# A change to a kernel

A Trainium2 kernel in Tile. Each change is traced through the code before it is run; then its result is given, and at the end why.

## The inputs

From the reference program:

~~~python
kernel_name = 'mk_adj_resnorm_d2_adj_1024_38a92d'
def setup_inputs(seed: int = 0):
    np.random.seed(seed)
    _w = jnp.asarray
    def _rec_inputs():
        import jax
        import jax.numpy as jnp
        _gk = jax.random.key(seed)
        x = -0.0003929 + 0.9999 * jax.random.normal(jax.random.fold_in(_gk, 1), (32, 512, 1024), jnp.float32)
        _w = (1.0 + jnp.arange(512, dtype=jnp.float32)) ** -0.5
        _w = _w / _w.mean()
        _pij = jnp.clip(0.0625 * _w[:, None] * _w[None, :], 0.0, 1.0)
        _a = jax.random.uniform(jax.random.fold_in(_gk, 2), (512, 512)) < _pij
        _a = jnp.logical_or(_a, jnp.swapaxes(_a, -1, -2))
        _a = jnp.logical_or(_a, jnp.eye(512, dtype=bool))
        _af = _a.astype(jnp.float32)
        _af = _af * jax.random.uniform(jax.random.fold_in(_gk, 3), (512, 512), jnp.float32, 0.05, 0.198159)
        adj = _af
        return x, adj
    x, adj = _rec_inputs()
    def _L0_gnn_setup():
        import jax, jax.numpy as jnp
        import numpy as np
        NEG_SLOPE = 0.01
        key = jax.random.key(seed)
        k1, k2, k3, k4, k5 = jax.random.split(key, 5)
        B, C, N, O = (32, 512, 1024, 512)
        x = jax.random.normal(k1, (B, C, N), dtype=jnp.float32)
        wq = jax.random.normal(k2, (C,), dtype=jnp.float32) * (1.0 / np.sqrt(C))
        wk = jax.random.normal(k3, (C,), dtype=jnp.float32) * (1.0 / np.sqrt(C))
        wm = jax.random.normal(k4, (O, C), dtype=jnp.float32) * (1.0 / np.sqrt(C))
        bm = jax.random.normal(k5, (O,), dtype=jnp.float32) * 0.01
        return {'x': x, 'wq': wq, 'wk': wk, 'wm': wm, 'bm': bm}
    _L0_gnn_all = _L0_gnn_setup()
    _L0_gnn_in = {k: v for k, v in _L0_gnn_all.items() if k in ('wq', 'wk', 'bm', )}
    del _L0_gnn_all
    def _L1_gnn_setup():
        import jax, jax.numpy as jnp
        import numpy as np
        DIM = 199
        K_HOP = 3
        def _khop_support(n, k):
            A = np.eye(n, dtype=np.float64)
            idx = np.arange(n)
            A[idx, (idx + 1) % n] = 1.0
            A[(idx + 1) % n, idx] = 1.0
            S = np.linalg.matrix_power(A, k)
            return (S > 0).astype(np.float32)
        key = jax.random.key(seed)
        kx, kk = jax.random.split(key)
        batch, n, f = (256, DIM, 1024)
        x = jax.random.normal(kx, (batch, n, f), dtype=jnp.float32)
        support = jnp.asarray(_khop_support(n, K_HOP))
        limit = float(np.sqrt(6.0 / (n + n)))
        kernel = jax.random.uniform(kk, (n, n), minval=-limit, maxval=limit, dtype=jnp.float32)
        bias = jnp.zeros((f,), dtype=jnp.float32)
        return {'x': x, 'support': support, 'kernel': kernel, 'bias': bias}
    _L1_gnn_all = _L1_gnn_setup()
    _L1_gnn_in = {k: v for k, v in _L1_gnn_all.items() if k in ('bias', )}
    del _L1_gnn_all
    return {
        "x": x,
        "adj": adj,
        "L0_gnn_wq": _L0_gnn_in["wq"],
        "L0_gnn_wk": _L0_gnn_in["wk"],
        "L0_gnn_bm": _L0_gnn_in["bm"],
        "L1_gnn_bias": _L1_gnn_in["bias"],
    }
~~~

## The kernel

This version passes the check below.

~~~python
from contextlib import ExitStack
import concourse.bass as bass
import concourse.tile as tile
from concourse import mybir
from concourse.masks import make_identity
from concourse._compat import with_exitstack
F32 = mybir.dt.float32
BF16 = mybir.dt.bfloat16
I8 = mybir.dt.int8
U32 = mybir.dt.uint32
AF = mybir.ActivationFunctionType
ALU = mybir.AluOpType
AX = mybir.AxisListType
NEG_SLOPE = 0.01
EPS = 1e-5
TINY = 2.0**-126
FAR = -1e30
@with_exitstack
def gat_gcn_resnorm_kernel(
    ctx: ExitStack,
    tc: tile.TileContext,
    x: bass.AP,
    adj: bass.AP,
    wq: bass.AP,
    wk: bass.AP,
    bm: bass.AP,
    bias: bass.AP,
    out: bass.AP,
):
    nc = tc.nc
    P = 128
    B, C, N = x.shape
    CT = C // P
    NT = N // P
    H = 512
    NH = N // H
    CE = C // 2 + 1
    ZW = C + 2
    G = P // 2
    RH = 60
    R = 2 * RH
    NB = N // R + 1
    LAST = N - (NB - 1) * R
    TL = 48
    NS = 2 * ((NB - 1) * RH + TL)
    const = ctx.enter_context(tc.tile_pool(name="const", bufs=1))
    xpool = ctx.enter_context(tc.tile_pool(name="xpool", bufs=12))
    tpool = ctx.enter_context(tc.tile_pool(name="tpool", bufs=2))
    ypool = ctx.enter_context(tc.tile_pool(name="ypool", bufs=4))
    vpool = ctx.enter_context(tc.tile_pool(name="vpool", bufs=4))
    junk = ctx.enter_context(tc.tile_pool(name="junk", bufs=1))
    small = ctx.enter_context(tc.tile_pool(name="small", bufs=3))
    ps_mm = ctx.enter_context(tc.tile_pool(name="ps_mm", bufs=3, space=bass.MemoryType.PSUM))
    ps_t = ctx.enter_context(tc.tile_pool(name="ps_t", bufs=1, space=bass.MemoryType.PSUM))
    dram = ctx.enter_context(tc.tile_pool(name="dram", bufs=1, space=bass.MemoryType.DRAM))
    ident = const.tile([P, P], F32, name="ident")
    make_identity(nc, ident)
    mhalf = const.tile([P, 1], F32, name="mhalf")
    nc.vector.memset(mhalf, -0.5)
    adj_sb = const.tile([P, CT, C], F32, name="adj_sb")
    nc.sync.dma_start(out=adj_sb, in_=adj.rearrange("(r p) c -> p r c", p=P))
    wq_sb = const.tile([P, CT], F32, name="wq_sb")
    nc.scalar.dma_start(out=wq_sb, in_=wq.rearrange("(t p) -> p t", p=P))
    wk_sb = const.tile([P, CT], F32, name="wk_sb")
    nc.scalar.dma_start(out=wk_sb, in_=wk.rearrange("(t p) -> p t", p=P))
    bm_sb = const.tile([P, CT], F32, name="bm_sb")
    nc.scalar.dma_start(out=bm_sb, in_=bm.rearrange("(t p) -> p t", p=P))
    bias_bc = const.tile([P, N], F32, name="bias_bc")
    nc.scalar.dma_start(out=bias_bc, in_=bias.partition_broadcast(P))
    tri = const.tile([P, 2, G], F32, name="tri")
    nc.vector.memset(tri, 1.0)
    for half in range(2):
        p0 = half * G
        nc.gpsimd.affine_select(
            out=tri[p0 : p0 + G, 0, :], in_=tri[p0 : p0 + G, 0, :], pattern=[[-2, G]],
            compare_op=ALU.is_ge, fill=0.0, base=half * RH, channel_multiplier=1,
        )
        nc.gpsimd.affine_select(
            out=tri[p0 : p0 + G, 1, :], in_=tri[p0 : p0 + G, 1, :], pattern=[[2, G]],
            compare_op=ALU.is_ge, fill=0.0, base=-2 - half * RH, channel_multiplier=-1,
        )
    nc.vector.memset(tri[:, :, 0:1], 1.0)
    for row, i in ((0, 0), (G, 1)):
        nc.vector.memset(tri[row : row + 1, i, :], 1.0)
        nc.vector.memset(tri[row : row + 1, 1 - i, :], 0.0)
    el = const.tile([P, 2], F32, name="el")
    nc.vector.memset(el[:, 0:1], 1.0)
    nc.vector.memset(el[:, 1:2], NEG_SLOPE)
    nc.vector.memset(el[0:1, :], 0.0)
    nc.vector.memset(el[G : G + 1, :], 0.0)
    nel = const.tile([P, 2], F32, name="nel")
    nc.vector.tensor_scalar(nel, el, -1.0, None, ALU.mult)
    first = const.tile([P, 2 * N - P], BF16, name="first")
    nc.vector.memset(first, TINY)
    nc.gpsimd.affine_select(
        out=first, in_=first, pattern=[[-1, 2 * N - P]], compare_op=ALU.is_ge,
        fill=0.0, base=N - P - 1, channel_multiplier=1,
    )
    zrow = const.tile([P, NT, ZW], F32, name="zrow")
    zs = const.tile([P, NB, ZW], F32, name="zs")
    nc.vector.memset(zs, 0.0)
    nc.vector.memset(zs[:, :, 0:1], FAR)
    nc.vector.memset(zs[:, :, C + 1 : ZW], 1.0)
    for row in (0, G):
        nc.vector.memset(zs[row : row + 1, :, C + 1 : ZW], 0.0)
    xs = {}
    def load(b, ct):
        xt = xpool.tile([P, N], F32, name=f"x_{b}_{ct}", tag="x")
        nc.sync.dma_start(out=xt, in_=x[b, ct * P : (ct + 1) * P, :])
        xs.setdefault(b, []).append(xt)
    for b in range(3):
        for ct in range(CT):
            load(b, ct)
    tdb = [dram.tile([3 * NS, ZW], F32, name=f"td{i}", tag=f"td{i}") for i in range(2)]
    for td in tdb:
        nc.sync.dma_start(
            out=td.rearrange("(s u) c -> s u c", u=3)[N:NS, 0, :], in_=zs[P + N - NS : P, 0, :]
        )
        odd = td.rearrange("(s w u) c -> s w (u c)", w=2, u=3)
        for r in range(0, NS // 2, P):
            n = min(P, NS // 2 - r)
            nc.sync.dma_start(
                out=odd[r : r + n, 1, ZW : 3 * ZW],
                in_=zs[0:n, 0:2, :].rearrange("p j c -> p (j c)"),
            )
    wmT = const.tile([P, CT, ZW], F32, name="wmT")
    for ct in range(CT):
        pt = ps_mm.tile([P, C], F32, name=f"pt_{ct}", tag="mm")
        for ot in range(CT):
            nc.tensor.transpose(
                pt[:, ot * P : (ot + 1) * P], adj_sb[:, ot, ct * P : (ct + 1) * P], ident
            )
        if ct % 2:
            nc.scalar.copy(wmT[:, ct, 1 : C + 1], pt)
        else:
            nc.vector.tensor_copy(wmT[:, ct, 1 : C + 1], pt)
    nc.vector.tensor_copy(wmT[:, :, 0], wq_sb)
    nc.vector.tensor_copy(wmT[:, :, C + 1], wk_sb)
    w1 = adj_sb
    nc.vector.tensor_tensor(w1, adj_sb, adj_sb, ALU.mult)
    for ct in range(CT):
        nc.vector.tensor_tensor(
            w1[:, ct, ct * P : (ct + 1) * P], w1[:, ct, ct * P : (ct + 1) * P], ident, ALU.add
        )
    lo, hi = slice(0, H), slice(H, N)
    nc.vector.tensor_tensor(bias_bc[:, hi], bias_bc[:, hi], bias_bc[:, lo], ALU.subtract)
    C2 = C // 2
    ws = const.tile([P, 3, CT // 2, C2], F32, name="ws")
    a11, a12 = w1[:, 0 : CT // 2, 0:C2], w1[:, CT // 2 : CT, 0:C2]
    a21, a22 = w1[:, 0 : CT // 2, C2:C], w1[:, CT // 2 : CT, C2:C]
    nc.vector.tensor_tensor(ws[:, 0], a21, a22, ALU.add)
    nc.vector.tensor_tensor(ws[:, 1], ws[:, 0], a11, ALU.subtract)
    nc.vector.tensor_tensor(ws[:, 2], a12, ws[:, 1], ALU.subtract)
    nc.vector.tensor_tensor(a21, a11, a21, ALU.subtract)
    quarters = {
        "A11": a11, "A12": a12, "A22": a22,
        "S1": ws[:, 0], "S2": ws[:, 1], "S3": a21, "S4": ws[:, 2],
    }
    lq = const.tile([P, 2 * NB * G], F32, name="lq")
    lw = lq.rearrange("p (k g) -> p k g", g=G)
    rows = const.tile([P, NT, 3 * ZW], F32, name="rows")
    room = {
        ("T1", 0): (5, 2), ("T2", 0): (5, 0), ("T2", 1): (5, 1),
        ("T1", 1): (6, 0), ("T3", 1): (6, 2), ("T3", 0): (6, 1),
        ("T4", 0): (7, 0), ("T4", 1): (7, 2),
    }
    info = {}
    ys = {}
    vs = {}
    ranks = {}
    due = {}
    us = {}
    ops = {}
    zps = {}
    tabs = {}
    tds = {}
    mixes = {}
    bws = {}
    qbs = {}
    tops = {}
    def project(b, nt, part):
        xb = xs[b]
        if part == 0:
            zps[b, nt] = ps_mm.tile([P, 2, H], F32, name=f"zp_{b}_{nt}", tag="mm")
        zp = zps[b, nt]
        for ct in range(part * CT // 2, (part + 1) * CT // 2):
            for h in range(2):
                nc.tensor.matmul(
                    zp[:, h, 0:CE],
                    xb[ct][:, nt * P : (nt + 1) * P],
                    wmT[:, ct, h * CE : (h + 1) * CE],
                    start=(ct == 0),
                    stop=(ct == CT - 1),
                )
        if part == 1:
            nc.scalar.copy(
                zrow[:, nt, :].rearrange("p (h c) -> p h c", h=2), zps.pop((b, nt))[:, :, 0:CE]
            )
    def peak(b):
        tops[b] = small.tile([P, 1], F32, name=f"q8_{b}", tag="q8")
        nc.vector.tensor_reduce(tops[b], zrow[:, :, 0], AX.X, ALU.max)
    def spread(b, to="lq"):
        pool, tag = (ps_mm, "mm") if to == "v" else (ps_t, "t")
        qb = pool.tile([P, N], F32, name=f"qb_{b}", tag=tag)
        for nt in range(NT):
            nc.tensor.transpose(
                qb[:, nt * P : (nt + 1) * P], zrow[:, nt, 0:1].to_broadcast([P, P]), ident
            )
        mx = ps_mm.tile([P, N], F32, name=f"mx_{b}", tag="mm")
        nc.tensor.transpose(mx[:, 0:P], tops.pop(b).to_broadcast([P, P]), ident)
        qmax = small.tile([P, 1], F32, name=f"qmax_{b}", tag="qmax")
        bw = small.tile([P, 2], F32, name=f"bw_{b}", tag="bw")
        nc.vector.tensor_reduce(qmax, mx[:, 0:P], AX.X, ALU.max)
        nc.vector.tensor_scalar(bw, nel, qmax, None, ALU.mult)
        if to == "v":
            qs = vpool.tile([P, N], F32, name=f"qs_{b}", tag="v")
            nc.scalar.copy(qs, qb)
            qb = qs
        elif to == "lq":
            qs = lq[:, 0:N]
            nc.scalar.copy(qs, qb)
        else:
            qs = qb
        kc = small.tile([P, NT], F32, name=f"kc_{b}", tag="kc")
        nc.vector.tensor_copy(kc, zrow[:, :, C + 1])
        nc.vector.memset(zrow[:, :, C + 1], 1.0)
        td = tdb[b % 2]
        rank = small.tile([P, NT], F32, name=f"rank_{b}", tag="rank")
        ranki = small.tile([P, NT], U32, name=f"ranki_{b}", tag="ranki")
        sgn = small.tile([P, NT], F32, name=f"sgn_{b}", tag="sgn")
        ranks[b] = (rank, ranki)
        tds[b] = td
        bws[b] = bw
        info[b] = (qs, kc, sgn, qmax)
        qbs[b] = qb
    def place(b, nt):
        rank, ranki = ranks[b]
        qs = qbs[b]
        o = N - P - nt * P
        lt = junk.tile([P, N], I8, name=f"lt_{b}_{nt}", tag="lt")
        nc.vector.scalar_tensor_tensor(
            lt, qs, zrow[:, nt, 0:1], first[:, o : o + N],
            ALU.subtract, ALU.is_lt, accum_out=rank[:, nt : nt + 1],
        )
        nc.vector.tensor_scalar(ranki[:, nt : nt + 1], rank[:, nt : nt + 1], 3.0, None, ALU.mult)
    def send(b, nt):
        td, ranki = tds[b], ranks[b][1]
        sc = nc.gpsimd.indirect_dma_start(
            out=td[:, :],
            out_offset=bass.IndirectOffsetOnAxis(ap=ranki[:, nt : nt + 1], axis=0),
            in_=zrow[:, nt, :],
            in_offset=None,
            bounds_check=3 * N - 3,
            oob_is_err=False,
        )
        tc.declare_no_dep(sc.ins, group=f"sc_{b}", reason="ranks are distinct")
        tc.add_to_no_dep_group(f"sc_{b}", sc.ins)
    def order(b, nt):
        place(b, nt)
        send(b, nt)
    def count(b, nt):
        qs, kc, sgn, qmax = info[b]
        sg = junk.tile([P, N], I8, name=f"sg_{b}_{nt}", tag="sg")
        nc.scalar.activation(
            sg, qs, AF.Sign, bias=kc[:, nt : nt + 1], accum_out=sgn[:, nt : nt + 1]
        )
    def share(b):
        qs, kc, sgn, qmax = info[b]
        half = small.tile([P, NT], U32, name=f"half_{b}", tag="half")
        nc.vector.tensor_scalar(half, sgn, -0.25, 0.25 * N - 0.25, ALU.mult, ALU.add)
        idx = small.tile([P, NT], U32, name=f"idx_{b}", tag="idx")
        nc.vector.tensor_scalar(idx, half, 2.0, None, ALU.mult)
        t = small.tile([P, 2, NT], F32, name=f"tk_{b}", tag="tk")
        nc.vector.tensor_scalar(t[:, 0, :], kc, qmax, 0.0, ALU.add, ALU.min)
        nc.vector.tensor_scalar(t[:, 1, :], kc, qmax, 0.0, ALU.add, ALU.max)
        tl = small.tile([P, NT], F32, name=f"tl_{b}", tag="tl")
        nc.vector.scalar_tensor_tensor(tl, t[:, 0, :], NEG_SLOPE, t[:, 1, :], ALU.mult, ALU.add)
        ac = small.tile([P, NT, 3], F32, name=f"ac_{b}", tag="ac")
        nc.scalar.activation(ac[:, :, 1], t[:, 0, :], AF.Exp, scale=1.0 - NEG_SLOPE)
        nc.scalar.activation(ac[:, :, 2], t[:, 1, :], AF.Exp, scale=NEG_SLOPE - 1.0)
        info[b] = (idx, ac, kc, tl)
    def fetch(b):
        zd = tds[b].rearrange("(s u) c -> s u c", u=3)
        full = zd[0 : (NB - 1) * R, 0, :].rearrange("(j q p) c -> q p j c", q=2, p=RH)
        for half in range(2):
            r = (NB - 1) * R + half * RH
            n = min(RH, N - r)
            nc.sync.dma_start(
                out=zs[half * G + 1 : half * G + 1 + n, NB - 1, :], in_=zd[r : r + n, 0, :]
            )
        for j0, j1 in ((0, 2), (NB - 2, NB - 1), (2, NB - 2)):
            for half in range(2):
                nc.sync.dma_start(
                    out=zs[half * G + 1 : half * G + 1 + RH, j0:j1, :],
                    in_=full[half, :, j0:j1, :],
                )
    def weigh(b, part):
        bw = bws[b]
        if part == 0:
            w = small.tile([P, 2, NB], F32, name=f"w_{b}", tag="w")
            tabs[b] = w
        w = tabs[b]
        some = ((NB - 2, NB), (0, 2)) if part == 0 else ((0, NB - 2), (2, NB))
        for i, (j0, j1) in enumerate(some):
            nc.scalar.activation(
                w[:, i, j0:j1], zs[:, j0:j1, 0], AF.Exp,
                bias=bw[:, i : i + 1], scale=el[:, i : i + 1],
            )
        for i, (j0, j1) in enumerate(some):
            if part == 1:
                j0, j1 = max(j0, 1), min(j1, NB - 1)
            k = j0 - 1 if i == 0 else NB - 1 + j0
            nc.vector.tensor_tensor(
                lw[:, k : k + j1 - j0],
                tri[:, i, :].unsqueeze(1).to_broadcast([P, j1 - j0, G]),
                w[:, i, j0:j1].unsqueeze(2).to_broadcast([P, j1 - j0, G]),
                ALU.mult,
            )
        if part == 1:
            ends = w.rearrange("p i j -> p (i j)")[:, 0 : 2 * NB : 2 * NB - 1]
            nc.vector.tensor_tensor(
                lw[:, 2 * NB - 2 :], tri, ends.unsqueeze(2).to_broadcast([P, 2, G]), ALU.mult
            )
    def table(b, step, by=nc.gpsimd, pool=ps_t):
        td = tds[b].rearrange("(s w u) c -> s w u c", w=2, u=3)
        tp = pool.tile([P, 2, H], F32, name=f"tp_{b}_{step}", tag="t" if pool is ps_t else "mm")
        js = (NB - 1 - step, step)
        ks = (js[0] - 1 if js[0] else 2 * NB - 2, 2 * NB - 1 if js[1] == NB - 1 else NB - 1 + js[1])
        for h in range(2):
            for i, j in enumerate(js):
                nc.tensor.matmul(
                    tp[i * G : (i + 1) * G, h, 0:CE], lw[:, ks[i], :],
                    zs[:, j, h * CE : (h + 1) * CE], start=True, stop=True,
                )
        ts = tpool.tile([P, ZW], F32, name=f"ts_{b}_{step}", tag="ts")
        nc.scalar.copy(ts.rearrange("p (h c) -> p h c", h=2), tp[:, :, 0:CE])
        for i, j in enumerate(js):
            to = j - 1 + 2 * i
            if 0 <= to < NB and i == 0:
                by.tensor_copy(zs[0:1, to, 1:ZW], ts[0:1, 1:ZW])
            elif 0 <= to < NB:
                nc.scalar.copy(zs[G : G + 1, to, 1:ZW], ts[G : G + 1, 1:ZW])
        for i, j in enumerate(js):
            n = RH if j < NB - 1 else TL
            nc.sync.dma_start(
                out=td[j * RH : j * RH + n, 0, 1 + i, :], in_=ts[i * G + 1 : i * G + 1 + n, :]
            )
    def pick(b, mt):
        idx = info[b][0]
        nc.gpsimd.indirect_dma_start(
            out=rows[:, mt, :],
            out_offset=None,
            in_=tds[b].rearrange("(s u) c -> s (u c)", u=3),
            in_offset=bass.IndirectOffsetOnAxis(ap=idx[:, mt : mt + 1], axis=0),
            bounds_check=N,
            oob_is_err=False,
        )
    def own(b, k0=0, k1=NT):
        idx, ac, kc, tl = info[b]
        if k0 == 0:
            g = rows.rearrange("p k (u c) -> p k u c", u=3)
            ra = small.tile([P, NT, 3], F32, name=f"ra_{b}", tag="ra")
            mixes[b] = (g, ra)
        g, ra = mixes[b]
        n, ks = k1 - k0, slice(k0, k1)
        t = small.tile([P, NT], F32, name=f"s_{b}_{k0}", tag="s")[:, 0:n]
        nc.vector.tensor_tensor(t, g[:, ks, 0, 0], kc[:, ks], ALU.add)
        nc.vector.scalar_tensor_tensor(t, t, NEG_SLOPE, t, ALU.mult, ALU.max)
        nc.vector.tensor_tensor(t, t, tl[:, ks], ALU.subtract)
        nc.scalar.activation(ac[:, ks, 0], t, AF.Exp)
    def norm(b, k0=0, k1=NT):
        idx, ac, kc, tl = info[b]
        g, ra = mixes[b]
        n, ks = k1 - k0, slice(k0, k1)
        den = small.tile([P, NT], F32, name=f"den_{b}_{k0}", tag="den")[:, 0:n]
        nc.vector.tensor_tensor(ra[:, ks], g[:, ks, :, C + 1], ac[:, ks], ALU.mult)
        nc.vector.tensor_reduce(den, ra[:, ks], AX.X, ALU.add)
        nc.vector.reciprocal(den, den)
        nc.vector.tensor_tensor(
            ra[:, ks], ac[:, ks], den.unsqueeze(2).to_broadcast([P, n, 3]), ALU.mult
        )
    def shares(b, k0=0, k1=NT):
        own(b, k0, k1)
        norm(b, k0, k1)
    def scale(b, some):
        g, ra = mixes[b]
        for k in some:
            u = g[:, k, 1, 1 : C + 1]
            nc.scalar.activation(u, u, AF.Copy, scale=ra[:, k, 1:2])
    def gain(b, some):
        g, ra = mixes[b]
        for k in some:
            u = g[:, k, 1, 1 : C + 1]
            for i in (2, 0):
                nc.vector.scalar_tensor_tensor(
                    u, g[:, k, i, 1 : C + 1], ra[:, k, i : i + 1], u, ALU.mult, ALU.add
                )
            us.setdefault(b, []).append(u)
    def stats(key, t):
        who = "_".join(str(i) for i in key)
        st = small.tile([P, NH, 6], F32, name=f"st_{who}", tag="st")
        for h in range(NH):
            nc.vector.bn_stats(st[:, h, :], t[:, h * H : (h + 1) * H])
        mv = small.tile([P, 2], F32, name=f"mv_{who}", tag="mv")
        nc.vector.bn_aggr(mv, st)
        due[key] = [t, mv]
    def root(*key):
        mv = due[key][1]
        rs = small.tile([P, 1], F32, name="rs_" + "_".join(str(i) for i in key), tag="rs")
        nc.gpsimd.tensor_scalar(rs, mv[:, 1:2], EPS, None, ALU.add)
        nc.gpsimd.tensor_tensor(rs, rs, mhalf, ALU.pow)
        due[key].append(rs)
    def shift(*key):
        t, mv, rs = due[key]
        nb = small.tile([P, 1], F32, name="nb_" + "_".join(str(i) for i in key), tag="nb")
        nc.vector.scalar_tensor_tensor(nb, mv[:, 0:1], -1.0, rs, ALU.mult, ALU.mult)
        due[key].append(nb)
    def apply(*key, by=None):
        t, mv, rs, nb = due.pop(key)
        if by is None:
            nc.scalar.activation(t, t, AF.Identity, bias=nb, scale=rs)
        else:
            by.tensor_scalar(t, t, rs, nb, ALU.mult, ALU.add)
    def turn(b, ot):
        ub = us[b]
        op = ps_mm.tile([P, N], F32, name=f"op_{b}_{ot}", tag="mm")
        for mt in range(NT):
            nc.tensor.transpose(
                op[:, mt * P : (mt + 1) * P], ub[mt][:, ot * P : (ot + 1) * P], ident
            )
        t = ypool.tile([P, N], F32, name=f"y_{b}_{ot}", tag="y")
        nc.scalar.activation(t, op, AF.Relu, bias=bm_sb[:, ot : ot + 1])
        ys.setdefault(b, []).append(t)
    def join(b, ot):
        if ot > 0:
            shift(0, b, ot - 1)
        t = ys[b][ot]
        nc.vector.tensor_tensor(t, t, xs[b][ot], ALU.add)
        stats((0, b, ot), t)
        if ot > 0:
            apply(0, b, ot - 1)
    def sums(b, *some):
        yt = ys[b]
        for name, a in some:
            k, u = room[name, a]
            t = rows[:, k, u * ZW : u * ZW + H]
            t1, t2 = [rows[:, k, u * ZW : u * ZW + H] for k, u in (room["T1", a], room["T2", a])]
            y1, y2 = yt[a], yt[CT // 2 + a]
            of, less = {
                "T1": (y1[:, hi], y1[:, lo]), "T2": (y2[:, hi], t1),
                "T3": (y2[:, hi], y1[:, hi]), "T4": (y2[:, lo], t2),
            }[name]
            (nc.gpsimd if a and name != "T1" else nc.vector).tensor_tensor(t, of, less, ALU.subtract)
    def layer1(b):
        yt = ys[b]
        def part(name, a):
            if name[0] == "Y":
                return yt[(CT // 2) * (name[1] == "2") + a][:, lo if name[2] == "1" else hi]
            k, u = room[name, a]
            return rows[:, k, u * ZW : u * ZW + H]
        def make(w, y, m):
            if m == 0 or b == B - 1:
                ops[b, w] = ps_mm.tile([P, 2, H], F32, name=f"o{w}_{b}_{m}", tag="mm")
            for a in range(CT // 2):
                nc.tensor.matmul(
                    ops[b, w][:, m, :], quarters[w][:, a, m * P : (m + 1) * P], part(y, a),
                    start=(a == 0), stop=(a == CT // 2 - 1),
                )
        def read(mt, half, w, m, *of):
            if (b, mt) not in vs:
                vs[b, mt] = vpool.tile([P, N], F32, name=f"v_{b}_{mt}", tag="v")
            x0 = ops[b, w][:, m, :] if w else vs[b, mt][:, half]
            x1 = bias_bc[:, half] if not of else vs[b, of[0]][:, of[1]]
            nc.vector.tensor_tensor(vs[b, mt][:, half], x0, x1, ALU.add)
        mul, get = [], {}
        for w, y in (
            ("A11", "Y11"), ("S1", "T1"), ("S2", "T2"), ("S3", "T3"),
            ("S4", "Y22"), ("A22", "T4"), ("A12", "Y21"),
        ):
            for m in range(2):
                mul.append(lambda w=w, y=y, m=m: make(w, y, m))
        for m in range(2):
            u, v = m, 2 + m
            for name, what in (
                ("c1", (u, lo, "A11", m)),
                ("c5", (v, hi, "S1", m)),
                ("u2", (u, hi, "S2", m, u, lo)),
                ("u3", (v, lo, "S3", m, u, hi)),
                ("u4", (u, hi, None, m, v, hi)),
                ("12", (u, hi, "S4", m, u, hi)),
                ("22", (v, hi, None, m, v, lo)),
                ("21", (v, lo, "A22", m, v, lo)),
                ("11", (u, lo, "A12", m, u, lo)),
            ):
                get[name, m] = lambda what=what: read(*what)
        def reads(*names):
            for name in names:
                for m in range(2):
                    get[name, m]()
        return mul, get, reads
    def stats1(b, mt):
        stats((1, b, mt), vs[b, mt])
        root(1, b, mt)
    def store(b, mt):
        nc.sync.dma_start(out=out[b, mt * P : (mt + 1) * P, :], in_=vs.pop((b, mt)))
    def rest(b, after):
        mul, get, reads = layer1(b)
        names = (("c1",), ("c5",), ("u2",), ("u3", "u4"), ("12", "22"), ("21",), ("11",))
        sums(b, ("T1", 0), ("T1", 1), ("T2", 0), ("T3", 0), ("T4", 0))
        for i in range(len(mul)):
            mul[i]()
            if i == 3:
                sums(b, ("T2", 1), ("T3", 1), ("T4", 1))
            for name in names[i // 2]:
                if b == B - 1:
                    get[name, i % 2]()
                elif i % 2:
                    reads(name)
            after(i)
    def last(b, late):
        halves = []
        def after(i):
            mt = 1
            if i == 0:
                late(b - 1)
            if i == 11:
                for mt in (2, 3):
                    stats1(b, mt)
                mt = 1
                st = small.tile([P, NH, 6], F32, name=f"st_1_{b}_{mt}", tag="st")
                nc.vector.bn_stats(st[:, 1, :], vs[b, mt][:, hi])
                halves.append(st)
                for mt in (2, 3):
                    shift(1, b, mt)
                    apply(1, b, mt)
                    store(b, mt)
            if i == 12:
                stats1(b, 0)
                shift(1, b, 0)
                apply(1, b, 0)
                store(b, 0)
        rest(b, after)
        t, st = vs[b, 1], halves[0]
        nc.vector.bn_stats(st[:, 0, :], t[:, lo])
        mv = small.tile([P, 2], F32, name=f"mv_1_{b}_1", tag="mv")
        nc.vector.bn_aggr(mv, st)
        due[1, b, 1] = [t, mv]
        root(1, b, 1)
        shift(1, b, 1)
        t, mv, rs, nb = due.pop((1, b, 1))
        nc.scalar.activation(t[:, lo], t[:, lo], AF.Identity, bias=nb, scale=rs)
        nc.vector.tensor_scalar(t[:, hi], t[:, hi], rs, nb, ALU.mult, ALU.add)
        for some in (lo, hi):
            nc.sync.dma_start(out=out[b, P : 2 * P, some], in_=t[:, some])
    def phase(s, mid, new, step=None, done=0):
        mul, get, reads = layer1(s)
        def rank(*some):
            for nt in some:
                if nt >= done:
                    place(new, nt)
                    if not done:
                        count(new, nt)
                if nt < 3:
                    send(new, nt)
        if step is not None:
            table(mid, step, pool=ps_mm)
        mul[0]()
        mul[1]()
        sums(s, ("T2", 1), ("T3", 1), ("T4", 1))
        rank(0, 1, 2)
        mul[2]()
        mul[3]()
        get["c1", 0]()
        rank(3)
        get["c1", 1]()
        rank(4, 5)
        for mt in range(5):
            pick(mid, mt)
        reads("c5")
        mul[4]()
        mul[5]()
        pick(mid, 5)
        rank(6)
        get["u2", 0]()
        rank(7)
        get["u2", 1]()
        send(new, 3)
        send(new, 4)
        mul[6]()
        mul[7]()
        pick(mid, 6)
        for nt in range(5, NT):
            send(new, nt)
        reads("u3", "u4")
        mul[8]()
        mul[9]()
        reads("12", "22")
        mul[10]()
        mul[11]()
        pick(mid, 7)
        fetch(new)
        reads("21")
        mul[12]()
        mul[13]()
        shares(mid, 0, NT // 2)
        scale(mid, range(NT // 2))
        reads("11")
        gain(mid, range(NT // 2))
    def begin():
        for z in range(NT):
            project(0, z, 0)
            project(0, z, 1)
        peak(0)
        spread(0, "v")
        for nt in range(NT):
            order(0, nt)
        fetch(0)
        for z in range(NT):
            if z == NT - 2:
                weigh(0, 0)
            if z == NT - 1:
                weigh(0, 1)
            project(1, z, 0)
            if z == NT - 1:
                table(0, 0)
            project(1, z, 1)
            count(0, z)
        table(0, 1)
        share(0)
        peak(1)
        spread(1, "v")
        for z in range(NT):
            step = 2 * z + 2
            for nt in range(2 * z, 2 * z + 2):
                if nt < NT:
                    place(1, nt)
            project(2, z, 0)
            if step < NB:
                table(0, step)
            if z < NT // 2:
                send(1, 2 * z)
            project(2, z, 1)
            if step + 1 < NB:
                table(0, step + 1)
            if z < NT // 2:
                send(1, 2 * z + 1)
            if z == NT // 2 - 1:
                fetch(1)
            if z >= NT // 2 - 1:
                for nt in range(2 * z - 6, min(2 * z - 4, NT)):
                    count(1, nt)
            if z == NT - 4:
                weigh(1, 0)
            if z == NT - 3:
                table(1, 0)
                for mt in range(NT):
                    pick(0, mt)
                weigh(1, 1)
            if z == NT - 2:
                table(1, 1, nc.vector)
        table(1, 2, nc.vector)
        peak(2)
        spread(2, "ps")
    def opening():
        for nt in range(NT // 2):
            place(2, nt)
            table(1, 3 + nt, pool=ps_mm)
        share(1)
        shares(0, 0, NT // 2)
        scale(0, range(NT // 2))
        count(2, 0)
        table(1, 7, pool=ps_mm)
        count(2, 1)
        gain(0, range(NT // 2))
        shares(0, NT // 2, NT)
        scale(0, range(NT // 2, NT))
        table(1, 8, pool=ps_mm)
        gain(0, range(NT // 2, NT))
        for nt in range(2, NT):
            count(2, nt)
        for ot in range(CT):
            turn(0, ot)
            join(0, ot)
            root(0, 0, ot)
            load(3, ot)
        shift(0, 0, CT - 1)
        apply(0, 0, CT - 1)
        sums(0, ("T1", 0), ("T1", 1), ("T2", 0), ("T3", 0), ("T4", 0))
        phase(0, 1, 2, done=NT // 2)
    def slot(s):
        new, mid, old = s + 2, s + 1, s - 1
        tz = NT // 2
        for z in range(NT):
            step, ot = 2 * (z - tz), z - tz
            if z == NT - 1:
                turn(s, CT - 1)
                sums(s, ("T1", 0), ("T1", 1))
            project(new, z, 0)
            if step >= 0:
                table(mid, step)
            if z == NT - 1:
                join(s, CT - 1)
                root(0, s, CT - 1)
            if 0 <= ot < CT - 1:
                turn(s, ot)
            project(new, z, 1)
            if z == 0:
                shares(s, NT // 2, NT)
                scale(s, (4, 5))
                gain(s, (4, 5))
            if z == 1:
                scale(s, (6, 7))
                gain(s, (6,))
            if z == 2:
                weigh(mid, 0)
                gain(s, (7,))
            if z == 3:
                for mt in (0, 1):
                    stats1(old, mt)
            if step == 0:
                weigh(mid, 1)
            if step >= 0:
                table(mid, step + 1, pool=ps_mm if z == NT - 1 else ps_t)
            if step == 4:
                share(mid)
            if 0 <= ot < CT - 1:
                join(s, ot)
                root(0, s, ot)
            if ot == 0:
                for mt in (0, 1):
                    shift(1, old, mt)
                    apply(1, old, mt, by=nc.vector)
                    store(old, mt)
            if ot == 1:
                for mt in (2, 3):
                    stats1(old, mt)
            if ot == 2:
                for mt in (2, 3):
                    shift(1, old, mt)
            if new + 1 < B and z >= tz:
                load(new + 1, ot)
        peak(new)
        shift(0, s, CT - 1)
        sums(s, ("T2", 0), ("T3", 0), ("T4", 0))
        spread(new)
        apply(0, s, CT - 1)
        for mt in (2, 3):
            apply(1, old, mt)
            store(old, mt)
        phase(s, mid, new, NB - 1)
    def end():
        s, mid, old = B - 2, B - 1, B - 3
        shares(s, NT // 2, NT)
        scale(s, range(NT // 2, NT))
        gain(s, range(NT // 2, NT))
        weigh(mid, 0)
        for ot in range(CT):
            turn(s, ot)
            table(mid, ot)
            if ot == 1:
                weigh(mid, 1)
            join(s, ot)
            root(0, s, ot)
            if ot == 1:
                for mt in (0, 1):
                    stats1(old, mt)
            if ot == 2:
                for mt in (0, 1):
                    shift(1, old, mt)
                    apply(1, old, mt, by=nc.vector)
                    store(old, mt)
        shift(0, s, CT - 1)
        apply(0, s, CT - 1)
        def late(b):
            for mt in (2, 3):
                stats1(b, mt)
            for mt in (2, 3):
                shift(1, b, mt)
                apply(1, b, mt, by=nc.vector)
                store(b, mt)
        def after(i):
            if CT + i < NB:
                table(mid, CT + i)
            if i == 0:
                late(old)
                share(mid)
            if i == 5:
                for mt in range(6):
                    pick(mid, mt)
            if i in (7, 11):
                pick(mid, 6 + (i - 7) // 4)
        rest(s, after)
        shares(mid, 0, NT // 2)
        scale(mid, range(NT // 2))
        gain(mid, (0, 1))
        own(mid, NT // 2, NT)
        gain(mid, (2, 3))
        norm(mid, NT // 2, NT)
        scale(mid, range(NT // 2, NT))
        gain(mid, range(NT // 2, NT))
        for ot in range(CT):
            turn(mid, ot)
            join(mid, ot)
            root(0, mid, ot)
            if ot == 1:
                for mt in (0, 1):
                    stats1(s, mt)
            if ot == 2:
                for mt in (0, 1):
                    shift(1, s, mt)
                    apply(1, s, mt, by=nc.vector)
                    store(s, mt)
        shift(0, mid, CT - 1)
        apply(0, mid, CT - 1)
        last(mid, late)
    with tc.manual_schedule():
        begin()
        opening()
        for s in range(1, B - 2):
            slot(s)
        end()
_INS = ["x", "adj", "L0_gnn_wq", "L0_gnn_wk", "L0_gnn_bm", "L1_gnn_bias"]
_OUTS = [((32, 512, 1024), "float32")]
def kernel(**inputs):
    import numpy as _np
    import concourse.bacc as _bacc
    import concourse.tile as _tile
    from concourse import mybir as _mybir
    from concourse.bass_utils import run_bass_kernel_spmd as _run
    nc = _bacc.Bacc("TRN2", target_bir_lowering=False, num_devices=1)
    arrays, args = {}, []
    for name in _INS:
        a = _np.ascontiguousarray(inputs[name])
        arrays[f"in_{name}_dram"] = a
        args.append(nc.dram_tensor(f"in_{name}_dram", a.shape, _mybir.dt.from_np(a.dtype), kind="ExternalInput").ap())
    for i, (shape, dtype) in enumerate(_OUTS):
        dt = _mybir.dt.from_np(_np.dtype(dtype))
        args.append(nc.dram_tensor(f"out_{i}_dram", shape, dt, kind="ExternalOutput").ap())
    with _tile.TileContext(nc) as tc:
        gat_gcn_resnorm_kernel(tc, *args)
    r = _run(nc, [arrays], core_ids=[0])
    got = tuple(r.results[0][f"out_{i}_dram"] for i in range(len(_OUTS)))
    return got[0]
~~~

## The check

Each version is built for the chip and then run in the instruction-level simulator with its race detector on. The run must end, and the outputs must be finite and agree with the reference within bounds. A version can fail by a data race, a semaphore race, a deadlock, NaN or inf, wrong values, a read of memory that it has not written, or a refusal by the build. The simulator fills memory that was never written with NaN and refuses most reads of bytes that still belong to an earlier tile. Tile gives a tile its slot at its first write; tiles of one tag take their slots in the order in which the code first writes them, while other ready work may be reordered; a deadlock over slots is found when the kernel is built. The race detector takes semaphore waits and drains, with what follows from them, as order. Queue order serves between TensorE's matmuls and transposes, except in the row-tile case below; on another engine it does not order a compute instruction's write after an earlier compute instruction's read, whatever the distance. It also counts as data races, when nothing orders them, two engines on one PSUM bank and 32-partition quadrant, reads included; two matmuls from different row tiles of one tiling mode into one bank and quadrant; and two Pool instructions in which different Q7 cores both read or both write the same 16 partitions, the cores being counted from each operand's start partition. A wait on an engine's compute instruction covers its earlier compute instructions. Most reads of SBUF or PSUM bytes last written under another tensor's name are refused, padding included.

## Change 1, to the kernel above

~~~diff
--- before.py
+++ after.py
@@ -199,6 +199,10 @@
     def peak(b):
         tops[b] = small.tile([P, 1], F32, name=f"q8_{b}", tag="q8")
         nc.vector.tensor_reduce(tops[b], zrow[:, :, 0], AX.X, ALU.max)
+        kc = small.tile([P, NT], F32, name=f"kc_{b}", tag="kc")
+        nc.vector.tensor_copy(kc, zrow[:, :, C + 1])
+        nc.vector.memset(zrow[:, :, C + 1], 1.0)
+        info[b] = kc
     def spread(b, to="lq"):
         pool, tag = (ps_mm, "mm") if to == "v" else (ps_t, "t")
         qb = pool.tile([P, N], F32, name=f"qb_{b}", tag=tag)
@@ -216,14 +220,9 @@
             qs = vpool.tile([P, N], F32, name=f"qs_{b}", tag="v")
             nc.scalar.copy(qs, qb)
             qb = qs
-        elif to == "lq":
+        else:
             qs = lq[:, 0:N]
             nc.scalar.copy(qs, qb)
-        else:
-            qs = qb
-        kc = small.tile([P, NT], F32, name=f"kc_{b}", tag="kc")
-        nc.vector.tensor_copy(kc, zrow[:, :, C + 1])
-        nc.vector.memset(zrow[:, :, C + 1], 1.0)
         td = tdb[b % 2]
         rank = small.tile([P, NT], F32, name=f"rank_{b}", tag="rank")
         ranki = small.tile([P, NT], U32, name=f"ranki_{b}", tag="ranki")
@@ -231,7 +230,7 @@
         ranks[b] = (rank, ranki)
         tds[b] = td
         bws[b] = bw
-        info[b] = (qs, kc, sgn, qmax)
+        info[b] = (qs, info[b], sgn, qmax)
         qbs[b] = qb
     def place(b, nt):
         rank, ranki = ranks[b]
@@ -459,7 +458,7 @@
             k, u = room[name, a]
             return rows[:, k, u * ZW : u * ZW + H]
         def make(w, y, m):
-            if m == 0 or b == B - 1:
+            if m == 0 or b == B - 1 and w in ("S4", "A12"):
                 ops[b, w] = ps_mm.tile([P, 2, H], F32, name=f"o{w}_{b}_{m}", tag="mm")
             for a in range(CT // 2):
                 nc.tensor.matmul(
@@ -475,7 +474,7 @@
         mul, get = [], {}
         for w, y in (
             ("A11", "Y11"), ("S1", "T1"), ("S2", "T2"), ("S3", "T3"),
-            ("S4", "Y22"), ("A22", "T4"), ("A12", "Y21"),
+            ("A22", "T4"), ("S4", "Y22"), ("A12", "Y21"),
         ):
             for m in range(2):
                 mul.append(lambda w=w, y=y, m=m: make(w, y, m))
@@ -487,9 +486,9 @@
                 ("u2", (u, hi, "S2", m, u, lo)),
                 ("u3", (v, lo, "S3", m, u, hi)),
                 ("u4", (u, hi, None, m, v, hi)),
-                ("12", (u, hi, "S4", m, u, hi)),
                 ("22", (v, hi, None, m, v, lo)),
                 ("21", (v, lo, "A22", m, v, lo)),
+                ("12", (u, hi, "S4", m, u, hi)),
                 ("11", (u, lo, "A12", m, u, lo)),
             ):
                 get[name, m] = lambda what=what: read(*what)
@@ -498,114 +497,123 @@
                 for m in range(2):
                     get[name, m]()
         return mul, get, reads
-    def stats1(b, mt):
-        stats((1, b, mt), vs[b, mt])
-        root(1, b, mt)
+    def stats1(b, *some):
+        for mt in some:
+            stats((1, b, mt), vs[b, mt])
+    def roots(b, *some):
+        for mt in some:
+            root(1, b, mt)
+    def ready(b, *some):
+        for mt in some:
+            shift(1, b, mt)
+        for mt in some:
+            apply(1, b, mt)
+            store(b, mt)
     def store(b, mt):
         nc.sync.dma_start(out=out[b, mt * P : (mt + 1) * P, :], in_=vs.pop((b, mt)))
     def rest(b, after):
         mul, get, reads = layer1(b)
-        names = (("c1",), ("c5",), ("u2",), ("u3", "u4"), ("12", "22"), ("21",), ("11",))
-        sums(b, ("T1", 0), ("T1", 1), ("T2", 0), ("T3", 0), ("T4", 0))
+        names = (("c1",), ("c5",), ("u2",), ("u3", "u4", "22"), ("21",), ("12",), ("11",))
         for i in range(len(mul)):
             mul[i]()
-            if i == 3:
-                sums(b, ("T2", 1), ("T3", 1), ("T4", 1))
+            if i == 0:
+                sums(b, ("T2", 0), ("T2", 1), ("T3", 1), ("T3", 0), ("T4", 1), ("T4", 0))
             for name in names[i // 2]:
-                if b == B - 1:
+                if b == B - 1 and i > 9:
                     get[name, i % 2]()
                 elif i % 2:
                     reads(name)
             after(i)
-    def last(b, late):
-        halves = []
+    def last(b):
+        parts = {}
+        def half(mt, h):
+            st = parts.setdefault(mt, small.tile([P, NH, 6], F32, name=f"st_1_{b}_{mt}", tag="st"))
+            nc.vector.bn_stats(st[:, h, :], vs[b, mt][:, h * H : (h + 1) * H])
+        def whole(mt):
+            t = vs[b, mt]
+            mv = small.tile([P, 2], F32, name=f"mv_1_{b}_{mt}", tag="mv")
+            nc.vector.bn_aggr(mv, parts[mt])
+            due[1, b, mt] = [t, mv]
+            root(1, b, mt)
+            shift(1, b, mt)
+            t, mv, rs, nb = due.pop((1, b, mt))
+            nc.scalar.activation(t[:, lo], t[:, lo], AF.Identity, bias=nb, scale=rs)
+            nc.vector.tensor_scalar(t[:, hi], t[:, hi], rs, nb, ALU.mult, ALU.add)
+            for some in (lo, hi):
+                nc.sync.dma_start(out=out[b, mt * P : (mt + 1) * P, some], in_=t[:, some])
         def after(i):
-            mt = 1
-            if i == 0:
-                late(b - 1)
+            if i in (0, 2):
+                stats1(b - 1, i, i + 1)
+                roots(b - 1, i, i + 1)
+                ready(b - 1, i, i + 1)
+            if i == 9:
+                stats1(b, 2, 3)
+                roots(b, 2, 3)
+            if i == 10:
+                half(0, 1)
             if i == 11:
-                for mt in (2, 3):
-                    stats1(b, mt)
-                mt = 1
-                st = small.tile([P, NH, 6], F32, name=f"st_1_{b}_{mt}", tag="st")
-                nc.vector.bn_stats(st[:, 1, :], vs[b, mt][:, hi])
-                halves.append(st)
-                for mt in (2, 3):
-                    shift(1, b, mt)
-                    apply(1, b, mt)
-                    store(b, mt)
-            if i == 12:
-                stats1(b, 0)
-                shift(1, b, 0)
-                apply(1, b, 0)
-                store(b, 0)
+                half(1, 1)
+                ready(b, 2, 3)
+            if i in (12, 13):
+                half(i - 12, 0)
+                whole(i - 12)
         rest(b, after)
-        t, st = vs[b, 1], halves[0]
-        nc.vector.bn_stats(st[:, 0, :], t[:, lo])
-        mv = small.tile([P, 2], F32, name=f"mv_1_{b}_1", tag="mv")
-        nc.vector.bn_aggr(mv, st)
-        due[1, b, 1] = [t, mv]
-        root(1, b, 1)
-        shift(1, b, 1)
-        t, mv, rs, nb = due.pop((1, b, 1))
-        nc.scalar.activation(t[:, lo], t[:, lo], AF.Identity, bias=nb, scale=rs)
-        nc.vector.tensor_scalar(t[:, hi], t[:, hi], rs, nb, ALU.mult, ALU.add)
-        for some in (lo, hi):
-            nc.sync.dma_start(out=out[b, P : 2 * P, some], in_=t[:, some])
-    def phase(s, mid, new, step=None, done=0):
+    def phase(s, mid, new):
         mul, get, reads = layer1(s)
         def rank(*some):
             for nt in some:
-                if nt >= done:
-                    place(new, nt)
-                    if not done:
-                        count(new, nt)
-                if nt < 3:
-                    send(new, nt)
-        if step is not None:
-            table(mid, step, pool=ps_mm)
+                place(new, nt)
+                count(new, nt)
         mul[0]()
         mul[1]()
-        sums(s, ("T2", 1), ("T3", 1), ("T4", 1))
-        rank(0, 1, 2)
+        rank(0, 1)
+        sums(s, ("T2", 0), ("T2", 1), ("T3", 1))
+        pick(mid, 0)
+        pick(mid, 1)
         mul[2]()
         mul[3]()
+        rank(2)
+        sums(s, ("T3", 0), ("T4", 1))
         get["c1", 0]()
+        for nt in range(3):
+            send(new, nt)
+            pick(mid, nt + 2)
         rank(3)
         get["c1", 1]()
-        rank(4, 5)
-        for mt in range(5):
-            pick(mid, mt)
-        reads("c5")
+        sums(s, ("T4", 0))
         mul[4]()
         mul[5]()
+        rank(4, 5)
         pick(mid, 5)
+        send(new, 3)
+        reads("c5")
+        mul[6]()
+        mul[7]()
         rank(6)
+        pick(mid, 6)
+        send(new, 4)
+        send(new, 5)
         get["u2", 0]()
         rank(7)
         get["u2", 1]()
-        send(new, 3)
-        send(new, 4)
-        mul[6]()
-        mul[7]()
-        pick(mid, 6)
-        for nt in range(5, NT):
-            send(new, nt)
-        reads("u3", "u4")
         mul[8]()
         mul[9]()
-        reads("12", "22")
+        pick(mid, 7)
+        send(new, 6)
+        send(new, 7)
+        fetch(new)
+        reads("u3", "u4", "22")
         mul[10]()
         mul[11]()
-        pick(mid, 7)
-        fetch(new)
         reads("21")
         mul[12]()
         mul[13]()
         shares(mid, 0, NT // 2)
         scale(mid, range(NT // 2))
+        reads("12")
+        gain(mid, (0, 1))
         reads("11")
-        gain(mid, range(NT // 2))
+        gain(mid, (2, 3))
     def begin():
         for z in range(NT):
             project(0, z, 0)
@@ -645,48 +653,41 @@
             if z < NT // 2:
                 send(1, 2 * z + 1)
             if z == NT // 2 - 1:
+                for mt in range(NT):
+                    pick(0, mt)
                 fetch(1)
             if z >= NT // 2 - 1:
                 for nt in range(2 * z - 6, min(2 * z - 4, NT)):
                     count(1, nt)
-            if z == NT - 4:
-                weigh(1, 0)
-            if z == NT - 3:
-                table(1, 0)
-                for mt in range(NT):
-                    pick(0, mt)
-                weigh(1, 1)
-            if z == NT - 2:
-                table(1, 1, nc.vector)
-        table(1, 2, nc.vector)
+        share(1)
         peak(2)
-        spread(2, "ps")
     def opening():
-        for nt in range(NT // 2):
-            place(2, nt)
-            table(1, 3 + nt, pool=ps_mm)
-        share(1)
         shares(0, 0, NT // 2)
         scale(0, range(NT // 2))
-        count(2, 0)
-        table(1, 7, pool=ps_mm)
-        count(2, 1)
         gain(0, range(NT // 2))
+        weigh(1, 0)
+        table(1, 0)
         shares(0, NT // 2, NT)
         scale(0, range(NT // 2, NT))
-        table(1, 8, pool=ps_mm)
-        gain(0, range(NT // 2, NT))
-        for nt in range(2, NT):
-            count(2, nt)
+        table(1, 1)
+        gain(0, (4, 5))
+        weigh(1, 1)
+        table(1, 2)
+        gain(0, (6, 7))
         for ot in range(CT):
             turn(0, ot)
+            if ot == CT - 1:
+                sums(0, ("T1", 0), ("T1", 1))
+            table(1, 3 + ot)
             join(0, ot)
             root(0, 0, ot)
             load(3, ot)
+        table(1, NB - 2, pool=ps_mm)
+        spread(2)
+        table(1, NB - 1, pool=ps_mm)
         shift(0, 0, CT - 1)
         apply(0, 0, CT - 1)
-        sums(0, ("T1", 0), ("T1", 1), ("T2", 0), ("T3", 0), ("T4", 0))
-        phase(0, 1, 2, done=NT // 2)
+        phase(0, 1, 2)
     def slot(s):
         new, mid, old = s + 2, s + 1, s - 1
         tz = NT // 2
@@ -698,9 +699,14 @@
             project(new, z, 0)
             if step >= 0:
                 table(mid, step)
+            if ot == 0:
+                roots(old, 0, 1)
+            if ot > 0:
+                root(0, s, ot - 1)
+            if ot == 2:
+                roots(old, 2, 3)
             if z == NT - 1:
                 join(s, CT - 1)
-                root(0, s, CT - 1)
             if 0 <= ot < CT - 1:
                 turn(s, ot)
             project(new, z, 1)
@@ -715,8 +721,7 @@
                 weigh(mid, 0)
                 gain(s, (7,))
             if z == 3:
-                for mt in (0, 1):
-                    stats1(old, mt)
+                stats1(old, 0, 1)
             if step == 0:
                 weigh(mid, 1)
             if step >= 0:
@@ -725,94 +730,78 @@
                 share(mid)
             if 0 <= ot < CT - 1:
                 join(s, ot)
-                root(0, s, ot)
             if ot == 0:
                 for mt in (0, 1):
                     shift(1, old, mt)
                     apply(1, old, mt, by=nc.vector)
                     store(old, mt)
             if ot == 1:
-                for mt in (2, 3):
-                    stats1(old, mt)
+                stats1(old, 2, 3)
             if ot == 2:
                 for mt in (2, 3):
                     shift(1, old, mt)
             if new + 1 < B and z >= tz:
                 load(new + 1, ot)
+        root(0, s, CT - 1)
         peak(new)
+        spread(new)
+        table(mid, NB - 1, pool=ps_mm)
         shift(0, s, CT - 1)
-        sums(s, ("T2", 0), ("T3", 0), ("T4", 0))
-        spread(new)
         apply(0, s, CT - 1)
         for mt in (2, 3):
             apply(1, old, mt)
             store(old, mt)
-        phase(s, mid, new, NB - 1)
+        phase(s, mid, new)
     def end():
         s, mid, old = B - 2, B - 1, B - 3
         shares(s, NT // 2, NT)
         scale(s, range(NT // 2, NT))
-        gain(s, range(NT // 2, NT))
+        gain(s, (4, 5))
         weigh(mid, 0)
+        table(mid, 0)
+        gain(s, (6,))
+        table(mid, 1)
+        gain(s, (7,))
+        weigh(mid, 1)
         for ot in range(CT):
             turn(s, ot)
-            table(mid, ot)
-            if ot == 1:
-                weigh(mid, 1)
+            if ot == CT - 1:
+                sums(s, ("T1", 0), ("T1", 1))
+            table(mid, 2 + ot)
             join(s, ot)
             root(0, s, ot)
-            if ot == 1:
-                for mt in (0, 1):
-                    stats1(old, mt)
-            if ot == 2:
-                for mt in (0, 1):
-                    shift(1, old, mt)
-                    apply(1, old, mt, by=nc.vector)
-                    store(old, mt)
         shift(0, s, CT - 1)
         apply(0, s, CT - 1)
-        def late(b):
-            for mt in (2, 3):
-                stats1(b, mt)
-            for mt in (2, 3):
-                shift(1, b, mt)
-                apply(1, b, mt, by=nc.vector)
-                store(b, mt)
+        share(mid)
         def after(i):
-            if CT + i < NB:
-                table(mid, CT + i)
-            if i == 0:
-                late(old)
-                share(mid)
+            if i in (0, 2, 4):
+                table(mid, CT + 2 + i // 2)
+            if i in (0, 2):
+                stats1(old, i, i + 1)
+                roots(old, i, i + 1)
+                ready(old, i, i + 1)
             if i == 5:
                 for mt in range(6):
                     pick(mid, mt)
-            if i in (7, 11):
-                pick(mid, 6 + (i - 7) // 4)
+            if i in (7, 9):
+                pick(mid, 6 + (i - 7) // 2)
+            if i == 11:
+                shares(mid, 0, NT // 2)
+                scale(mid, range(NT // 2))
+                gain(mid, range(NT // 2))
         rest(s, after)
-        shares(mid, 0, NT // 2)
-        scale(mid, range(NT // 2))
-        gain(mid, (0, 1))
-        own(mid, NT // 2, NT)
-        gain(mid, (2, 3))
-        norm(mid, NT // 2, NT)
+        shares(mid, NT // 2, NT)
         scale(mid, range(NT // 2, NT))
         gain(mid, range(NT // 2, NT))
         for ot in range(CT):
             turn(mid, ot)
+            if ot == CT - 1:
+                sums(mid, ("T1", 0), ("T1", 1))
             join(mid, ot)
             root(0, mid, ot)
-            if ot == 1:
-                for mt in (0, 1):
-                    stats1(s, mt)
-            if ot == 2:
-                for mt in (0, 1):
-                    shift(1, s, mt)
-                    apply(1, s, mt, by=nc.vector)
-                    store(s, mt)
         shift(0, mid, CT - 1)
         apply(0, mid, CT - 1)
-        last(mid, late)
+        last(mid)
     with tc.manual_schedule():
         begin()
         opening()
~~~

### Trace

1. The hunks, in order.
- `peak`/`spread`: `kc_b` and the `zrow[:, :, C + 1]` memset move into `peak`; the `"ps"` variant goes, so non-"v" always copies to `lq[:, 0:N]`; `info[b]` briefly holds `kc` alone.
- `make`: for `b == B - 1`, only S4 and A12 get a PSUM tile per `m`. A22 now precedes S4, and "22", "21" precede "12".
- `stats1`, `roots`, `ready` split; `rest` and `last` are rescheduled, with `half`/`whole` in `last`.
- `phase` loses `step` and `done`; sums, picks, sends and reads move.
- `begin`: `pick(0)` moves to z = 3, `share(1)` is added, and batch 1 tables leave. `opening`, `slot` and `end` are reordered.

2. Constants: NB = 1024 // 120 + 1 = 9, G = 64, `lq` = 1152 columns, `lw` slots 0..17. `ps_mm` has 3 slots of two banks, `ps_t` one, 8 banks in all. `small` has 3 slots per tag, `vpool` 4.

3. Does `spread` overwrite weights still needed? It writes `lq[:, 0:1024]`, `lw` 0..15. In `opening`, `table(1, NB - 2)` precedes it: js = (1, 7), ks = (0, 15). `table(1, NB - 1)` follows: js = (0, 8), ks = (16, 17), columns 1024..1151. `slot` has the same arrangement. The ranges are disjoint.

4. Are weights ready per table? `weigh` part 0 writes `lw[6:8]` and `lw[8:10]`; table 0 uses (7, 8) and table 1 uses (6, 9). Part 1 writes 0..5, 10..15 and 16..17. `opening` runs weigh 0, tables 0, 1, weigh 1, tables 2, 3..6, 7, 8. `end` runs weigh 0, tables 0, 1, weigh 1, tables 2..5, then 6, 7, 8 at i = 0, 2, 4. Each step occurs once, ascending, so the carry rows in `zs` hold.

5. Is `kc` taken early enough and kept? `spread` reads only column 0 of `zrow`; `peak` copies column C + 1 before setting it to 1.0, and sends come later. After `peak(2)`, `info[2]` is a bare tile until `spread(2)`; between them only `info[0]` is unpacked. Slots: kc_0 (read by `own(0, 4, 8)` in `opening`), kc_1 and kc_2 make 3 of 3. kc_3 comes in `slot(1)`, after `own(0, ...)`.

6. Early `pick(0)`: at z = 3 step is 8, so `table(0, 8)` is issued first; step 9 fails `< NB`. `share(0)` came earlier. `send(1, 6)` and `send(1, 7)` precede `fetch(1)`. Counts for batch 1 run z = 3: 0,1 to z = 6: 6,7, so `share(1)` after the loop has all eight columns of `sgn`.

7. Rows reused as Strassen operands: do picks destroy them? Row 5 holds T1/0, T2/0, T2/1; row 6 T1/1, T3; row 7 T4. In `phase`, `pick(mid, 5)` follows mul 4, 5 (S2 with T2) and `sums(s, ("T4", 0))`, the last readers of T2. `pick(mid, 6)` follows mul 6, 7; `pick(mid, 7)` follows mul 8, 9, which are now A22 with T4. In `rest(30)`, picks 0..5 come at i = 5, 6 at i = 7, 7 at i = 9. Writes into (5,1) and (6,1), which hold `u` of tiles 5 and 6, come only in `phase` or `rest`, after every `turn`. T1 goes to (5,2) and (6,0), free after `gain`.

8. Are T operands normalised? T1 is formed at the last `turn`, before `join(s, 3)`; `join(s, 2)` has already applied y1. T2, T3, T4 wait for `phase`, after `apply(0, s, CT - 1)`. Each T is formed before its multiplication: T2 before mul 4, T3 before mul 6, T4/0 before mul 8.

9. Order of combinations: "u4" adds old `vs[v, hi]` before "22" changes it; "22" adds `vs[v, lo]` before "21" changes it; "12" only adds onto `(u, hi)` after "u4". `phase` reads `"u3", "u4", "22"`, then "21", "12", "11"; `rest` does the same. The values are unchanged.

10. PSUM slots in `phase`: A11, S1, S2 fill three; "c1" frees A11 for S3, "c5" frees S1 for A22, "u2" frees S2 for S4, "u3" frees S3 for A12. Each release is written before the next claim. For batch 31, S4 with m = 0 is read by `get["12", 0]` at i = 10 before `ops` is replaced at i = 11; A12 likewise at 12 and 13. All other `ops` tiles hold both m, each bank written before read. `qb` holds `ps_t` through `phase`, where no `ps_t` tile is claimed; the table after `spread` uses `ps_mm`.

11. Small slots in `slot`, `mv`: old0, old1, s0 = 3 at z = 4; the shifts then free old0, old1. At z = 5, s0 is shifted before s1, then old2, old3: 3. At z = 6, s1 is shifted before s2: 3. `rs`: s1, old2, old3 at z = 6; s1 is applied before `root(0, s, 2)` at z = 7; s2 is applied before `root(0, s, 3)`: 3. `nb`: old2, old3 and one more. No tag needs four. Each `shift` also finds its `root` earlier: `root(0, s, ot - 1)` precedes `join(s, ot)`.

12. `vpool` at the tail: batch 29 tiles 0, 1 are stored at i = 0, before "c1" at i = 1 claims two; tiles 2, 3 at i = 2, before "c5" at i = 3. `last` repeats this with batch 30. Statistics of batch 31: tiles 2, 3 at i = 9, after "22" (i = 7) and "21" (i = 9). `half(0, 1)` at i = 10 follows "12"; `half(0, 0)` at i = 12 follows "11". Values are final.

13. Does `parts.setdefault(mt, small.tile(...))` harm? The second call for each mt makes a tile that is discarded, unwritten; the first is returned. A slot is given at first write, so the spare takes none; live `st` tiles are two. The name repeats, and how the builder treats that is not printed.

14. New engine choices: the carries of tables 1 and 2 for batch 1 go to GpSimd, SBUF to SBUF on partition 0 on both sides, so one Q7 core. The Trainium skill forbids GpSimd PSUM; `ts` and `zs` are SBUF. `place` reads PSUM on VectorE while `count` reads `lq` on ScalarE, so they share no bank.

15. Forecast: no fault was found. The riskiest access is `table(mid, NB - 1, pool=ps_mm)` after `spread(new)` has rewritten `lq`; ks = (16, 17) closes it. The residual doubt is the spare `st` tile. A pass is expected.

Verdict before the run: it passes the check (chance of passing: 86 in 100).

### Result

The version passed the check.

## Why change 1 passed

A near version deadlocked:

~~~text
DeadlockException: Deadlock detected!
Tile v_30_0_18198 (needed by I-18199, InstTensorTensor from kernel.py::473) is waiting for a slot of tag 'v' of pool 'vpool' (bufs=4); all of that tag's slots are held by v_29_0_17837, v_29_1_17862, v_29_2_17886, v_29_3_17888.
If the tiles on a line above must be live at the same time, raise bufs= for their tag or give some of them another tag.
  line 835, in kernel: with _tile.TileContext(nc) as tc:
~~~

From that version to this one:

~~~diff
--- before.py
+++ after.py
@@ -517,5 +517,5 @@
         for i in range(len(mul)):
             mul[i]()
-            if i == 1:
+            if i == 0:
                 sums(b, ("T2", 0), ("T2", 1), ("T3", 1), ("T3", 0), ("T4", 1), ("T4", 0))
             for name in names[i // 2]:
@@ -543,9 +543,8 @@
                 nc.sync.dma_start(out=out[b, mt * P : (mt + 1) * P, some], in_=t[:, some])
         def after(i):
-            if i == 1:
-                for some in ((0, 1), (2, 3)):
-                    stats1(b - 1, *some)
-                    roots(b - 1, *some)
-                    ready(b - 1, *some)
+            if i in (0, 2):
+                stats1(b - 1, i, i + 1)
+                roots(b - 1, i, i + 1)
+                ready(b - 1, i, i + 1)
             if i == 9:
                 stats1(b, 2, 3)
@@ -776,16 +775,10 @@
         share(mid)
         def after(i):
-            if i == 1:
-                table(mid, CT + 2)
-                stats1(old, 0, 1)
-                roots(old, 0, 1)
-                ready(old, 0, 1)
-            if i == 2:
-                table(mid, CT + 3)
-                stats1(old, 2, 3)
-                roots(old, 2, 3)
-                ready(old, 2, 3)
-            if i == 4:
-                table(mid, CT + 4)
+            if i in (0, 2, 4):
+                table(mid, CT + 2 + i // 2)
+            if i in (0, 2):
+                stats1(old, i, i + 1)
+                roots(old, i, i + 1)
+                ready(old, i, i + 1)
             if i == 5:
                 for mt in range(6):
~~~

The easiest place to break was tag `v`: `vpool` has `bufs=4`, and batch 29's four tiles still hold all four slots when `end` calls `rest(30)`. At i = 1 `rest` runs `reads("c1")`, whose adds are the first writes of `v_30_0` and `v_30_1`. Only afterwards does it call `after(1)`.

In this version `after(0)` meets `if i in (0, 2):` and runs `stats1`, `roots` and `ready` for tiles 0 and 1. `ready` ends in `store`, so two slots are released ahead of "c1". `after(2)` releases tiles 2 and 3 before `reads("c5")` claims two more at i = 3.

In the near version, `end`'s `after` began that work at `if i == 1:`, behind the "c1" adds. The message fits: `v_30_0`, needed by I-18199, an InstTensorTensor, waits while `v_29_0` to `v_29_3` hold every slot. The statistics that lead to their stores come later in the code and on the same VectorE, which `tc.manual_schedule()` holds to the written order, so no slot can be freed.

The near version's `last` had the same order for batches 30 and 31. That is not run, since the build stopped earlier.

On a chip. No chip run of this version is shown, and a pass in the simulator leaves that open.

The trace in hindsight. The forecast was right. Step 12 decided it: "batch 29 tiles 0, 1 are stored at i = 0, before "c1" at i = 1 claims two", then tiles 2 and 3 at i = 2 before "c5" at i = 3, and the same in `last`. Recounted, two releases precede two claims each time, within four slots.

Step 13 left open how the builder treats the repeated `st` name from the unwritten spare tile; the pass shows that the build accepts it. The closing step named `table(mid, NB - 1, pool=ps_mm)` as the riskiest access. Its slots 16 and 17 do lie beyond the 1024 columns that `spread` rewrites, but the near version broke at the place of step 12.

To carry over. When a change moves the work that ends in a tile's `store` within a callback, check whether the callback runs before or after the loop body's first write to the next tile of that tag, and count the slots released by then.
